# A change to a kernel

A Trainium2 kernel in raw Bass. Each change is traced through the code before it is run; then its result is given, and at the end why.

## The inputs

From the reference program:

~~~python
kernel_name = 'mk_gnn_preln_d2_gnn_r16_192b42'
~~~

The reference program's inputs, by name, type and shape:

~~~text
x: float32 [3125, 256]
src: int32 [100000]
dst: int32 [100000]
edge_attr_64: float32 [100000, 64]
edge_type_16: int32 [100000]
L0_gnn_W1: float32 [320, 256]
L0_gnn_b1: float32 [256]
L0_gnn_W2: float32 [256, 256]
L0_gnn_b2: float32 [256]
L0_gnn_Wg: float32 [320, 256]
L0_gnn_bg: float32 [256]
L0_gnn_gamma: float32 [256]
L0_gnn_beta: float32 [256]
L1_gnn_Wf: float32 [16, 256, 256]
L1_gnn_Wb: float32 [16, 256, 256]
L1_gnn_loop_weight: float32 [256, 256]
L1_gnn_forward_bias: float32 [256]
L1_gnn_backward_bias: float32 [256]
L1_gnn_self_bias: float32 [256]
~~~

## The kernel

This version passes the check below. Parts that the changes do not touch are left out, as marked.

~~~python
import concourse.bass as bass
from concourse import mybir
from contextlib import ExitStack
F32 = mybir.dt.float32
F32R = mybir.dt.float32r
I32 = mybir.dt.int32
ALU = mybir.AluOpType
ACT = mybir.ActivationFunctionType
AX = mybir.AxisListType
RMAX = bass.bass_isa.ReduceOp.max
P = 128
NODES, H, DE, RELS = 3125, 256, 64, 16
EDGES = 100000
NB = -(-NODES // P)
NPAD = NB * P
LAST = NODES - (NB - 1) * P
J = 4
SE = J * P
ST = -(-EDGES // SE)
COLS = ST * J
HK = H // P
AW = H + 2
NQ = RELS
EPS = 1e-5
NW = 15
OB = 6
SI = COLS // 8
S1 = 12
T1 = 2 * SI + NQ // 2 + 1
S2 = SI // 4 + 1
T2 = T1 + 2 * SI + 4
RG = 4
RI = P // RG
RR = COLS // RG
RP = ST // RG
GS = 4
QS = 24
# ... lines 38 to 40 left out
def gnn_program(nc, x, dst_l, src_l, typ_l, ea_t, W1, b1, W2, b2, Wg, bg, gamma, beta,
                Wrel, Wl, fbias, bbias, sbias, out):
    ptab = nc.dram_tensor("ptab", (NPAD, 2 * H), F32, kind="Internal").ap()
    proj = [nc.dram_tensor(f"proj{d}", (RELS * NPAD, H), F32, kind="Internal").ap() for d in range(2)]
    sorted1 = nc.dram_tensor("sorted1", (P, COLS), F32, kind="Internal").ap()
    sorted2 = nc.dram_tensor("sorted2", (P, COLS), F32, kind="Internal").ap()
    ctx = ExitStack()
    with ctx:
        def sb(name, shape, dt=F32):
            return ctx.enter_context(nc.sbuf_tensor(name, shape, dt))
        def pb(name, shape):
            return ctx.enter_context(nc.psum_tensor(name, shape, F32))
        def sem(name):
            return ctx.enter_context(nc.semaphore(name))
        res = sb("res", [P, NB, H])
        acc = sb("acc", [P, NB, AW])
        stats = sb("stats", [P, NB, 6])
        mv = sb("mv", [P, NB, 2])
        rstd = sb("rstd", [P, NB])
        nmr = sb("nmr", [P, NB])
        inv = sb("inv", [P, NB])
        eps_t = sb("eps_t", [P, 1])
        ones_c = sb("ones_c", [P, 1])
        ws = sb("ws", [P, 2, 2, 2 * H], F32R)
        w2s = ws[:, 0, :, :].rearrange("p c (k f) -> p c k f", k=HK)
        wbs = ws[:, 1, :, :]
        bias_k = sb("bias_k", [P, 2, H], F32R)
        ones_k = sb("ones_k", [P, P], F32R)
        fbias_b = sb("fbias_b", [P, H])
        some = sb("some", [P, NB])
        brow = sb("brow", [1, 2 * H])
        ones_row = sb("ones_row", [1, P])
        gamma_b = sb("gamma_b", [P, H])
        beta_b = sb("beta_b", [P, H])
        sbias_b = sb("sbias_b", [P, H])
        ident = sb("ident", [P, P])
        iota = sb("iota", [P, P])
        base = sb("base", [P, NB])
        dst_f = sb("dst_f", [P, COLS])
        src_f = sb("src_f", [P, COLS])
        row_src = sb("row_src", [P, COLS], I32)
        src_t = sb("src_t", [P, COLS], I32)
        key = sb("key", [P, COLS])
        srt = sb("srt", [P, COLS])
        row_dst = sb("row_dst", [P, COLS], I32)
# ... lines 86 to 90 left out
        fa = sb("fa", [P, 10240])
        pbuf = fa[:, 0:4096].rearrange("p (a j f) -> p a j f", a=2, j=J)
        gate = fa[:, 4096:6144].rearrange("p (a j f) -> p a j f", a=2, j=J)
        ea = fa[:, 8192:9216].rearrange("p (a e) -> p a e", a=2)
        dst_i, typ_i = (fa[:, n * COLS:(n + 1) * COLS].bitcast(I32) for n in range(2))
        wbraw = fa[:, 2400:2912]
        tstage = fa[:, 3072:4096].rearrange("p (a f) -> p a f", a=2)
        scr = [fa[:, 4096 + n * COLS:4096 + (n + 1) * COLS] for n in range(4)]
        w2raw = fa[:, 7232:7744]
        hTt = fa[:, 8192:8704].rearrange("p (a k n) -> p a k n", a=2, k=HK)
        wtop = fa[:, 9216:10240].rearrange("p (k f) -> p k f", k=HK)
        bias_raw = fa[0:2, 8704:8704 + 2 * H].rearrange("p (d f) -> p d f", d=2)
        gbuf = fa[:, 0:GS * J * AW].rearrange("p (a j f) -> p a j f", a=GS, j=J)
        pstage = [fa[:, 4224 + n * 512:4736 + n * 512].rearrange("p (r f) -> p r f", r=2) for n in range(5)]
        wlraw = fa[:, 7232:7744]
        src_blk = fa[:, 7232:7232 + COLS]
# ... lines 107 to 111 left out
        hr = sb("hr", [P, 16896], F32R)
        uT = hr[:, 0:4096].rearrange("p (a c k e) -> p a c k e", a=2, c=2, k=HK)
        eas = hr[:, 4096:5120].rearrange("p (a e) -> p a e", a=2)
        msg = hr[:, 5120:9216].rearrange("p (a c j f) -> p a c j f", a=2, c=2, j=J)
        onehot0 = hr[:, 9216:9216 + 3 * SE].rearrange("p (a j n) -> p a j n", a=3, j=J)
        hT = hr[:, 0:12800].rearrange("p (c k n) -> p c k n", c=2, k=HK)
        wsp = hr[:, 12800:16896].rearrange("p (a c k f) -> p a c k f", a=2, c=2, k=HK)
        slot_iota, slot_base = srt[:, 0:P].bitcast(I32), srt[:, P:P + NB].bitcast(I32)
        PARTS = ((1, 0), (0, 1), (0, 0))
        pu = pb("pu", [P, HK, SE])
        pg = pb("pg", [P, J, H])
        pc = pb("pc", [P, J, H])
        pa = pb("pa", [P, 2, SE])
        pslots = [pu[:, 0, :], pu[:, 1, :], pg[:, 0:2, :].rearrange("p j f -> p (j f)"),
                  pg[:, 2:4, :].rearrange("p j f -> p (j f)"), pc[:, 0:2, :].rearrange("p j f -> p (j f)")]
        s_memset = sem("s_memset")
        s_x = sem("s_x")
        s_xlast = sem("s_xlast")
        s_idx = sem("s_idx")
        s_w = sem("s_w")
        s_xzero = sem("s_xzero")
        s_dve = sem("s_dve")
        s_pool = sem("s_pool")
        s_go = sem("s_go")
        s_var = [sem(f"s_var{k}") for k in range(3)]
        s_std = [sem(f"s_std{k}") for k in range(3)]
        s_norm = [sem(f"s_norm{k}") for k in range(3)]
# ... lines 139 to 145 left out
        s_wlo = sem("s_wlo")
        s_h = [sem(f"s_h{k}") for k in range(3)]
        s_tr = [sem(f"s_tr{k}") for k in range(2)]
        s_hT = [sem(f"s_hT{k}") for k in range(2)]
        s_tab = sem("s_tab")
        s_tabc = sem("s_tabc")
        s_tabst = [sem(f"s_tabst{k}") for k in range(2)]
        s_wmm = [sem(f"s_wmm{k}") for k in range(2)]
        s_wall = [sem(f"s_wall{k}") for k in range(2)]
        s_win = [sem(f"s_win{k}") for k in range(2)]
        s_ready = sem("s_ready")
        s_sort = sem("s_sort")
        s_step = sem("s_step")
# ... lines 159 to 193 left out
        def past(s, n):
            return not isinstance(s, int) or s >= n
        def evacuate(eng, copy, q, b):
            n = b % 5
            eng.wait_ge(s_proj, NB * q + b + 1)
            if b >= 5:
                eng.wait_ge(s_pst[n], 16 * (5 * q + b // 5))
            elif past(q, 1):
                eng.wait_ge(s_pst[n], 16 * 5 * q)
            copy(pstage[n].rearrange("p r f -> p (r f)"), pslots[n]).then_inc(s_pev[n], 1)
        def supertiles(eng):
            yield 0, 0, 0
            yield 1, 1, 0
            with eng.Fori(0, ST // 2 - 1) as i:
                yield 2 * i + 2, 0, i + 1
                yield 2 * i + 3, 1, i + 1
        def windows_of(eng, k, s, n):
            _, words = nc.values_load_multi_w_load_instructions(
                win[k][0:1, bass.ds(s, n)], engines=(eng.engine,), min_val=0, max_val=(1 << 24) - 1,
                skip_runtime_bounds_check_because="the program packs them")
            return [(bounded(eng, w & 31), bounded(eng, (w >> 5) & 31), (w >> 10) & 0x3FFF) for w in words]
        def bounded(eng, v):
            return eng.snap(nc.s_assert_within(v, 0, NB - 1, skip_runtime_bounds_check_because="they are blocks' numbers"))
        def quads(eng):
            for n in range(GS):
                yield n, n, 0
            with eng.Fori(1, ST // GS) as i:
                for n in range(GS):
                    yield GS * i + n, n, i
        @block.sync
        def _(sp):
            for t, a in ((dst_i, dst_l), (src_t, src_l), (typ_i, typ_l)):
                sp.dma_start(t[:, :], a).then_inc(s_idx, 16)
            sp.dma_start(res[:, 0:NB - 1, :], x[0:(NB - 1) * P, :].rearrange("(b p) f -> p b f", p=P)).then_inc(s_x, 16)
            for n, w in enumerate((W1, Wg)):
                sp.dma_start(wtop[:, :, n * H:(n + 1) * H], w[0:H, :].rearrange("(k p) f -> p k f", p=P)).then_inc(s_w, 16)
                for h in range(2):
                    sp.dma_start(wbraw[h * DE:(h + 1) * DE, n * H:(n + 1) * H], w[H:H + DE, :]).then_inc(s_w, 16)
            sp.dma_start(w2raw.rearrange("p (k f) -> p k f", k=HK), W2.rearrange("(k p) f -> p k f", p=P)).then_inc(s_w, 16)
            sp.dma_start(brow[:, 0:H], b1).then_inc(s_w, 16)
            sp.dma_start(brow[:, H:2 * H], bg).then_inc(s_w, 16)
            for d, bias in enumerate((b2, bbias)):
                sp.dma_start(bias_raw[:, d, :], bias.to_broadcast([2, H])).then_inc(s_w, 16)
            for t, a in ((gamma_b, gamma), (beta_b, beta), (sbias_b, sbias), (fbias_b, fbias)):
                sp.dma_start(t[:, :], a.to_broadcast([P, H])).then_inc(s_w, 16)
            sp.wait_ge(s_xzero, 1)
            sp.dma_start(res[0:LAST, NB - 1, :], x[(NB - 1) * P:NODES, :]).then_inc(s_xlast, 16)
            for b in range(NB):
                sp.wait_ge(s_tabc, b + 1)
                sp.dma_start(ptab[b * P:(b + 1) * P, :], tstage[:, b % 2, :]).then_inc(s_tabst[b % 2], 16)
            sp.wait_ge(s_tab, NB)
            sp.wait_ge(s_ready, 1)
            for s, par, pair in supertiles(sp):
                if past(s, 2):
                    sp.wait_ge(s_eal, s - 1)
                for h in range(2):
# ... lines 250 to 253 left out
            def load_weights(q, par):
                for kk in range(HK):
                    sp.dma_start(wraw[:, par, kk, :, :],
                                 wv[bass.ds(q, 1), :, kk, :, :].rearrange("q p r f -> (q p) r f")).then_inc(s_wrel[par], 16)
            def store_projections(q, d):
                for b in range(NB):
                    n = b % 5
                    sp.wait_ge(s_pev[n], 5 * q + b // 5 + 1)
                    sp.dma_start(pv[d][bass.ds(q - d * (NQ // 2), 1), :, b, :, :].rearrange("q p r f -> (q p) r f"),
                                 pstage[n]).then_inc(s_pst[n], 16)
            def relations(i, d, last=False):
                for u in range(2):
                    q = 2 * i + u
                    store_projections(q, d)
                    if not last:
                        sp.wait_ge(s_wlo, q + 1)
                        load_weights(q + 2, u)
# ... lines 271 to 273 left out
            sp.wait_ge(s_add[0], ST)
            sp.dma_start(wlraw.rearrange("p (k f) -> p k f", k=HK), Wl.rearrange("(k p) f -> p k f", p=P)).then_inc(s_w2, 16)
            with sp.Fori(0, NQ // 4) as i:
                relations(i, 0)
# ... lines 278 to 297 left out
            for b in range(0, NB - 1, OB):
                sp.wait_ge(s_final, b + OB)
                sp.dma_start(out[b * P:(b + OB) * P, :].rearrange("(b p) f -> p b f", p=P), res[:, b:b + OB, :]).then_inc(s_out, 16)
            sp.wait_ge(s_final, NB)
            sp.dma_start(out[(NB - 1) * P:NODES, :], res[0:LAST, NB - 1, :]).then_inc(s_out, 16)
            sp.wait_ge(s_out, 16 * ((NB - 1) // OB + 1))
        @block.gpsimd
        def _(pool):
            nc.gpsimd.iota(slot_iota, pattern=[[1, P]], base=0, channel_multiplier=0)
            nc.gpsimd.iota(slot_base, pattern=[[P, NB]], base=0, channel_multiplier=0)
            nc.gpsimd.memset(ident[:, :], 0.0)
            nc.gpsimd.memset(ones_row[:, :], 1.0).then_inc(s_pool, 1)
            pool.wait_ge(s_pool, 1)
            nc.gpsimd.affine_select(out=ident[:, :], in_=ident[:, :], compare_op=ALU.not_equal, fill=1.0,
                                    base=0, pattern=[[-1, P]], channel_multiplier=1).then_inc(s_memset, 1)
            def reduce_windows(k):
                pool.wait_ge(s_wmm[k], 1)
                nc.gpsimd.partition_all_reduce(wall[k].rearrange("p a s -> p (a s)"),
                                               wred.rearrange("p a s -> p (a s)"), P, RMAX).then_inc(s_wall[k], 1)
            for k in range(3):
                for c, more in ((s_xoh[k], 0), (s_xagg[k], 0), (s_xadd[k], 1)):
                    pool.sem_inc(c, NB + more)
            reduce_windows(0)
            for k in range(2):
                pool.wait_ge(s_tabst[k], 16 * ((NB + 1 - k) // 2))
            pool.wait_ge(s_ready, 1)
            for s, n, rnd in quads(pool):
                if past(s, 2):
                    pool.wait_ge(s_u, s - 1)
                    pool.wait_ge(s_gsum, s - 1)
                pool.wait_ge(s_plan, GS // 2 * rnd + n // 2 + 1)
                pool.sem_inc(s_go, 1)
                for j in range(J):
                    pool.indirect_dma_start(pbuf[:, n % 2, j, :], None, ptab[:, :],
                                            bass.IndirectOffsetOnAxis(ap=slot[:, n, j:j + 1], axis=0)
                                            ).then_inc(s_gath[0][n % 2], 16)
            pool.wait_ge(s_zero[0], 1)
            for k in (1, 2):
                if k == 2:
                    reduce_windows(1)
                for n in range(5):
                    pool.wait_ge(s_pst[n], 16 * 5 * (NQ // 2) * k)
                for s, n, rnd in quads(pool):
                    if past(s, GS):
                        pool.wait_ge(s_add[k], s - GS + 1)
                    elif k == 2:
                        pool.wait_ge(s_add[1], ST)
                    pool.wait_ge(s_rows, (k - 1) * (ST // 2) + GS // 2 * rnd + n // 2 + 1)
                    pool.sem_inc(s_go, 1)
                    for j in range(J):
                        pool.indirect_dma_start(gbuf[:, n, j, 0:H], None, proj[k - 1][:, :],
                                                bass.IndirectOffsetOnAxis(ap=gslot[:, n, j:j + 1], axis=0)
                                                ).then_inc(s_gath[k][n], 16)
        @block.scalar
        def _(act):
            def sqrt_var(k):
                act.wait_ge(s_var[k], 1)
                nc.scalar.activation(rstd[:, :], mv[:, :, 1], ACT.Sqrt, bias=eps_t[:, 0:1]).then_inc(s_std[k], 1)
            def normalise(k, b, src, func):
                if b == 0:
                    act.wait_ge(s_norm[k], 1)
                nc.scalar.activation(acc[:, b, 0:H], src[:, b, 0:H], func, bias=nmr[:, b:b + 1],
                                     scale=rstd[:, b:b + 1]).then_inc(s_h[k], 1)
            sqrt_var(0)
            for b in range(NB):
                normalise(0, b, res, ACT.Relu)
            for b in range(NB):
                act.wait_ge(s_tab, b + 1)
                if b >= 2:
                    act.wait_ge(s_tabst[b % 2], 16 * (b // 2))
                nc.scalar.activation(tstage[:, b % 2, :], pu[:, b % 2, :], ACT.Copy).then_inc(s_tabc, 1)
            def features_high(s, par, pair):
                act.wait_ge(s_ea[par], 32 * (pair + 1))
                if past(s, 2):
                    act.wait_ge(s_u, s - 1)
                    act.wait_ge(s_g, s - 1)
                nc.scalar.copy(eas[:, par, :], ea[:, par, :]).then_inc(s_eah, 1)
            def relu_high(s, par):
                act.wait_ge(s_u, s + 1)
                if past(s, 2):
                    act.wait_ge(s_core, s - 1)
                for k in range(HK):
                    last = nc.scalar.activation(uT[:, par, 0, k, :], pu[:, k, :], ACT.Relu)
                last.then_inc(s_relu, 1)
            def gates(s, par):
                act.wait_ge(s_gsum, s + 1)
                nc.scalar.activation(gate[:, par, :, :], gate[:, par, :, :], ACT.Sigmoid).then_inc(s_gate, 1)
            def messages_high(s, par):
                act.wait_ge(s_msg, s + 1)
                if past(s, 2):
                    act.wait_ge(s_add[0], s - 1)
                nc.scalar.copy(msg[:, par, 0, :, :], gate[:, par, :, :]).then_inc(s_mhi, 1)
            def take_plan(s, n):
                nc.scalar.copy(slot[:, n:n + 2, :].rearrange("p a c -> p (a c)"),
                               src_t[:, bass.ds(J * s, 2 * J)]).then_inc(s_plan, 1)
            def l0_quad(r, first=False, last=False):
                for u in range(GS):
                    if u == 0:
# ... lines 396 to 416 left out
            def transposed_high(b):
                act.wait_ge(s_tr[1], b + 1)
                nc.scalar.copy(hT[:, 0, :, b * P:(b + 1) * P],
                               pa[:, b % 2, 0:H].rearrange("p (k n) -> p k n", k=HK)).then_inc(s_hhi, 1)
# ... lines 421 to 425 left out
            def relations(i, next_i, every=False):
                for u in range(2):
                    if next_i is True or u == 0:
                        weights_high(2 * i + u + 1, 1 - u, i + u)
                    for b in range(NB):
                        if every or b % 5 % 2 == 0:
                            evacuate(act, nc.scalar.copy, 2 * i + u, b)
            def weights_high(q, par, half):
                act.wait_ge(s_wrel[par], 16 * HK * (half + 1))
                if past(q, 2):
                    act.wait_ge(s_proj, NB * (q - 1))
                nc.scalar.copy(wsp[:, par, 0, :, :].rearrange("p k f -> p (k f)"),
                               wraw[:, par, :, :, :].rearrange("p k r f -> p (k r f)")).then_inc(s_whi, 1)
# ... lines 439 to 445 left out
            for b in range(NB):
                act.wait_ge(s_mean, b + 1)
                nc.scalar.copy(acc[:, b, :], iota[:, 0:1].to_broadcast([P, AW])).then_inc(s_zero[1], 1)
        @block.tensor
        def _(pe):
            def transposes(k, b):
                pe.wait_ge(s_h[2 * k], b + 1)
                if b >= 2:
                    pe.wait_ge(s_hT[k], b - 1)
                for kk in range(HK):
                    last = nc.tensor.transpose(pa[:, b % 2, kk * P:(kk + 1) * P], acc[:, b, kk * P:(kk + 1) * P], ident[:, :])
                last.then_inc(s_tr[k], 1)
            def table(b):
                pe.wait_ge(s_hT[0], b + 1)
                if b >= 2:
                    pe.wait_ge(s_tabc, b - 1)
                for kk in range(HK):
                    nc.tensor.matmul(pu[:, b % 2, :], hTt[:, b % 2, kk, :], wtop[:, kk, :], start=(kk == 0), stop=False)
                nc.tensor.matmul(pu[:, b % 2, :], ones_row[:, :], brow[:, :], start=False, stop=True).then_inc(s_tab, 1)
            def own(b):
                pe.wait_ge(s_hT[1], b + 1)
                if b >= 2:
                    pe.wait_ge(s_selfadd, b - 1)
                for n, (a, c) in enumerate(PARTS):
                    for kk in range(HK):
                        last = nc.tensor.matmul(pu[:, b % 2, 0:H], hT[:, a, kk, b * P:(b + 1) * P], w2s[:, c, kk, :],
                                                start=(n == kk == 0), stop=(n == 2 and kk == HK - 1))
                last.then_inc(s_self, 1)
            pe.wait_ge(s_memset, 1)
            transposes(0, 0)
            pe.wait_ge(s_w, 16 * NW)
            for b in range(NB):
                if b + 1 < NB:
                    transposes(0, b + 1)
                table(b)
            pe.wait_ge(s_tabc, NB)
            pe.wait_ge(s_ready, 1)
            def edge_products(s, par, pair):
# ... lines 484 to 515 left out
            def products(k, bank, at, parts, width):
                keys = onehot if k else onehot0
                todo = [(j, rows) for rows in parts for j in range(J)]
                for n, (j, rows) in enumerate(todo):
                    last = nc.tensor.matmul(pa[:, bank, 0:width], keys[:, at, j, :], rows[:, j, :],
                                            start=(n == 0), stop=(n == len(todo) - 1))
                return last
# ... lines 523 to 537 left out
            def sum_messages(s, par, w):
                sum_edges(0, s, par, [msg[:, par, c, :, :] for c in (1, 0)], (s_mlo, s + 1), H, w)
            def sum_messages_further(par, w):
                sum_further(0, par, [msg[:, par, c, :, :] for c in (1, 0)], H, w)
            def sum_projections(k, s, n, rnd, w):
                sum_edges(k, s, n % 2, [gbuf[:, n, :, :]], (s_gath[k][n], 16 * J * (rnd + 1)), AW, w)
                sum_further(k, n % 2, [gbuf[:, n, :, :]], AW, w)
# ... lines 545 to 583 left out
            def forward_relations(i):
                for u in range(2):
                    pe.wait_ge(s_wlo, 2 * i + u + 1)
                    for b in range(NB):
                        project(2 * i + u, u, b, 0)
# ... lines 589 to 604 left out
            pe.wait_ge(s_add[1], ST)
            pe.wait_ge(s_win[1], 1)
            for s, n, rnd in quads(pe):
                if n == 0:
# ... lines 609 to 611 left out
        def _(dve):
            n_link = [0]
            def link(ins):
                n_link[0] += 1
                ins.then_inc(s_dve, 1)
                dve.wait_ge(s_dve, n_link[0])
            def ln_statistics(k, src):
                for b in range(NB):
                    last = nc.vector.bn_stats(stats[:, b, :], src[:, b, 0:H])
                link(last)
                for b in range(NB):
                    last = nc.vector.bn_aggr(mv[:, b, :], stats[:, b, :])
                last.then_inc(s_var[k], 1)
                dve.wait_ge(s_std[k], 1)
                link(nc.vector.reciprocal(rstd[:, :], rstd[:, :]))
                nc.vector.scalar_tensor_tensor(out=nmr[:, :], in0=mv[:, :, 0], scalar=-1.0, in1=rstd[:, :],
                                               op0=ALU.mult, op1=ALU.mult).then_inc(s_norm[k], 1)
            def evacuate_hT(k, b):
                dve.wait_ge(s_tr[k], b + 1)
                pt = pa[:, b % 2, 0:H].rearrange("p (k n) -> p k n", k=HK)
                if k == 0:
                    if b >= 2:
                        dve.wait_ge(s_tab, b - 1)
                    nc.vector.tensor_copy(hTt[:, b % 2, :, :], pt).then_inc(s_hT[k], 1)
                else:
                    cols = slice(b * P, (b + 1) * P)
                    dve.wait_ge(s_hhi, b + 1)
                    nc.vector.tensor_tensor(hT[:, 1, :, cols], pt, hT[:, 0, :, cols], ALU.subtract).then_inc(s_hT[k], 1)
            def add_own(b):
                dve.wait_ge(s_self, b + 1)
                last = nc.vector.scalar_tensor_tensor(out=res[:, b, :], in0=pu[:, b % 2, 0:H], scalar=2.0,
                                                      in1=res[:, b, :], op0=ALU.mult, op1=ALU.add)
                last.then_inc(s_selfadd, 1)
            def window_extremes(k, blk):
                v = blk.rearrange("p (s j) -> p s j", j=J)
                nc.vector.tensor_reduce(wred[:, 0, :], v, AX.X, ALU.max)
                link(nc.vector.tensor_reduce(wred[:, 1, :], v, AX.X, ALU.min))
                nc.vector.tensor_scalar(wred[:, 1, :], wred[:, 1, :], -1.0, None, ALU.mult).then_inc(s_wmm[k], 1)
            def windows(k):
                dve.wait_ge(s_wall[k], 1)
                last, first_neg, extra, count = wall[k][0:1, 0, :], wall[k][0:1, 1, :], wex[k][:, 0, :], wex[k][:, 1, :]
                link(nc.vector.tensor_tensor(extra, last, first_neg, ALU.add))
                link(nc.vector.tensor_tensor_scan(count, extra, extra, float(NB), ALU.add, ALU.bypass))
                link(nc.vector.tensor_tensor(count, count, extra, ALU.subtract))
                link(nc.vector.tensor_tensor(count, count, first_neg, ALU.add))
                link(nc.vector.scalar_tensor_tensor(out=count, in0=count, scalar=32.0, in1=last, op0=ALU.mult, op1=ALU.add))
                nc.vector.scalar_tensor_tensor(out=win[k][:, :], in0=count, scalar=32.0, in1=first_neg,
                                               op0=ALU.mult, op1=ALU.subtract).then_inc(s_win[k], 1)
            nc.vector.memset(res[:, NB - 1, :], 0.0).then_inc(s_xzero, 1)
            nc.vector.memset(bias_k[:, :, :].bitcast(F32), 0.0)
            link(nc.vector.memset(ones_k[:, :].bitcast(F32), 1.0))
            nc.vector.memset(eps_t[:, :], EPS)
            link(nc.vector.memset(ones_c[:, :], 1.0))
            dve.wait_ge(s_memset, 1)
            nc.vector.tensor_copy(base[:, :], slot_base)
            link(nc.vector.tensor_copy(iota[:, :], slot_iota))
            dst_blk = row_src[:, :]
            dve.wait_ge(s_idx, 48)
            nc.vector.tensor_copy(dst_f[:, :], dst_i)
            nc.vector.tensor_copy(src_f[:, :], src_t[:, :])
            nc.vector.tensor_copy(scr[1], typ_i)
            link(nc.vector.tensor_scalar(dst_blk, dst_i, 7, None, ALU.logical_shift_right))
            nc.vector.tensor_copy(scr[0], dst_blk)
            link(nc.vector.tensor_scalar(scr[1], scr[1], float(NPAD), None, ALU.mult))
            window_extremes(0, scr[0])
            nc.vector.tensor_tensor(row_src[:, :], scr[1], src_f[:, :], ALU.add)
            nc.vector.tensor_tensor(row_dst[:, :], scr[1], dst_f[:, :], ALU.add)
            key_i = key[:, :].bitcast(I32)
            link(nc.vector.tensor_scalar(key_i, src_t[:, :], 4096, 16, ALU.bitwise_or, ALU.logical_shift_left))
            link(nc.vector.tensor_tensor(key_i, key_i, row_dst[:, :], ALU.bitwise_or))
            def split(parts, raw):
                link(nc.vector.tensor_copy(parts[0], raw))
                nc.vector.tensor_tensor(parts[1], raw, parts[0], ALU.subtract)
            def split_row(parts, raw):
                link(nc.vector.tensor_copy(parts, raw))
                link(nc.vector.tensor_tensor(raw, raw, parts, ALU.subtract))
                link(nc.vector.tensor_scalar(parts, parts, ident[0:2, 0:1], None, ALU.mult))
                link(nc.vector.scalar_tensor_tensor(out=parts, in0=raw, scalar=ident[0:2, 1:2], in1=parts,
                                                    op0=ALU.mult, op1=ALU.add))
            windows(0)
            dve.wait_ge(s_win[0], 1)
            dve.wait_ge(s_x, 16)
            dve.wait_ge(s_xlast, 16)
            ln_statistics(0, res)
            dve.wait_ge(s_w, 16 * NW)
            split([w2s[:, c, :, :].rearrange("p k f -> p (k f)") for c in range(2)], w2raw)
            split([wbs[:, c, :] for c in range(2)], wbraw)
            split_row(bias_k[0:2, :, :], bias_raw)
            for b in range(NB):
                evacuate_hT(0, b)
            nc.vector.memset(ones_c[:, :], 1.0).then_inc(s_ready, 1)
            dve.wait_ge(s_ready, 1)
            def add_gathered(s, par, pair):
                dve.wait_ge(s_g, s + 1)
                dve.wait_ge(s_gath[0][par], 16 * J * (pair + 1))
                if past(s, 2):
                    dve.wait_ge(s_mlo, s - 1)
                nc.vector.tensor_tensor(gate[:, par, :, :], pg[:, :, :], pbuf[:, par, :, H:2 * H], ALU.add).then_inc(s_gsum, 1)
            def features_low(s, par):
                dve.wait_ge(s_eah, s + 1)
                low = slice(DE, 2 * DE)
                nc.vector.tensor_tensor(eas[low, par, :], ea[low, par, :], eas[low, par, :], ALU.subtract).then_inc(s_eal, 1)
            def relu_low(s, par):
                dve.wait_ge(s_relu, s + 1)
                nc.vector.scalar_tensor_tensor(out=uT[:, par, 1, :, :], in0=pu[:, :, :], scalar=0.0, in1=uT[:, par, 0, :, :],
                                               op0=ALU.max, op1=ALU.subtract).then_inc(s_ulo, 1)
            def one_hot(k, s, par, keys, w):
                lo, hi, wx = w
                if past(s, 2):
                    dve.wait_ge(s_agg[k], s - 1)
                compare(k, par, lo, s, keys).then_inc(s_oh[k], 1)
            def compare(k, at, b, s, keys):
                nodes = iota[:, :].unsqueeze(1).to_broadcast([P, J, P])
                own_keys = keys[:, bass.ds(J * s, J)].unsqueeze(2).to_broadcast([P, J, P])
                return nc.vector.scalar_tensor_tensor(out=(onehot if k else onehot0)[:, at, :, :], in0=nodes, scalar=base[:, bass.ds(b, 1)],
                                                      in1=own_keys, op0=ALU.add, op1=ALU.is_equal)
            def messages(s, par):
                dve.wait_ge(s_core, s + 1)
                dve.wait_ge(s_gate, s + 1)
                nc.vector.tensor_tensor(gate[:, par, :, :], gate[:, par, :, :], pc[:, :, :], ALU.mult).then_inc(s_msg, 1)
            def messages_low(s, par):
                dve.wait_ge(s_mhi, s + 1)
                if past(s, 2):
                    dve.wait_ge(s_add[0], s - 1)
                nc.vector.tensor_tensor(msg[:, par, 1, :, :], gate[:, par, :, :], msg[:, par, 0, :, :],
                                        ALU.subtract).then_inc(s_mlo, 1)
            def add_sums(k, s, par, keys, width, w):
                lo, hi, wx = w
                def add_block(b):
                    dve.wait_ge(s_add[k], s + 1)
                    dve.wait_ge(s_xadd[k], wx + b)
                    dve.wait_ge(s_xagg[k], wx + b)
                    t = acc[:, bass.ds(b, 1), 0:width].rearrange("p o f -> p (o f)")
                    nc.vector.tensor_tensor(t, t, pa[:, 1 - par, 0:width], ALU.add).then_inc(s_xadd[k], 1)
# ... lines 746 to 771 left out
                def add_block(b):
                    dve.wait_ge(s_add[0], s + 1)
                    dve.wait_ge(s_xadd[0], wx + b)
                    dve.wait_ge(s_xagg[0], wx + b)
                    t = acc[:, bass.ds(b, 1), 0:H].rearrange("p o f -> p (o f)")
                    nc.vector.tensor_tensor(t, t, pa[:, 1 - par, 0:H], ALU.add).then_inc(s_xadd[0], 1)
# ... lines 778 to 793 left out
            messages_low(0, 0)
            def l0_pair(i, first=False, last=False):
                w = ([None] if first else []) + windows_of(dve, 0, 2 * i - 3 + first, 4 - first)
                for u in range(2):
# ... lines 798 to 817 left out
            add_further(ST - 2, 0, w[1])
            add_first(ST - 1, 1, w[2])
            add_further(ST - 1, 1, w[2])
            dve.wait_ge(s_xadd[0], w[2][2] + w[2][1] + 1)
            dve.wait_ge(s_add[0], ST)
            ln_statistics(1, acc)
            a, g = acc[:, :, 0:H], lambda t: t[:, :].unsqueeze(1).to_broadcast([P, NB, H])
            dve.wait_ge(s_h[1], NB)
            link(nc.vector.tensor_tensor(a, a, g(gamma_b), ALU.mult))
            link(nc.vector.tensor_tensor(a, a, g(beta_b), ALU.add))
            nc.vector.tensor_tensor(res[:, :, :], res[:, :, :], a, ALU.add).then_inc(s_x1, 1)
            dve.wait_ge(s_x1, 1)
            ln_statistics(2, res)
            dve.wait_ge(s_w2, 16)
            split([w2s[:, c, :, :].rearrange("p k f -> p (k f)") for c in range(2)], wlraw)
            nc.vector.memset(gbuf[:, :, :, H:AW], 1.0)
            link(nc.vector.memset(ones_c[:, :], 1.0))
            for b in range(NB):
                evacuate_hT(1, b)
                if b >= 1:
# ... lines 838 to 843 left out
            def weights_low(q, par):
                dve.wait_ge(s_whi, q + 1)
                nc.vector.tensor_tensor(wsp[:, par, 1, :, :].rearrange("p k f -> p (k f)"),
                                        wraw[:, par, :, :, :].rearrange("p k r f -> p (k r f)"),
                                        wsp[:, par, 0, :, :].rearrange("p k f -> p (k f)"), ALU.subtract).then_inc(s_wlo, 1)
            def sort_step(before, c):
                if not isinstance(before, int) or before > 0:
                    dve.wait_ge(s_sort, before)
                    dve.sem_inc(s_step, 1)
                top = tops[:, 8 * c:8 * c + 8]
                nc.vector.max(out=top, in_=key[:, :]).then_inc(s_sort, 1)
                dve.wait_ge(s_sort, before + 1)
                dve.sem_inc(s_step, 1)
                nc.vector.match_replace(out=key[:, :], in_to_replace=top, in_values=key[:, :], imm_value=0.0).then_inc(s_sort, 1)
            def keep_sorted(before, it, n):
                if not isinstance(it, int):
                    it = dve.snap(nc.s_assert_within(it, 0, SI - n, skip_runtime_bounds_check_because="the callers see to it"))
                dve.wait_ge(s_sort, before)
                nc.vector.tensor_copy(srt[:, bass.ds(8 * it, 8 * n)], tops[:, 0:8 * n]).then_inc(s_sort, 1)
# ... lines 863 to 869 left out
            def sort_rest():
                rest = SI - S1 * (NQ // 2)
                before = T1 - 2 * rest - 1
                for n in range(rest):
                    sort_step(before + 2 * n, n)
                keep_sorted(before + 2 * rest, SI - rest, rest)
# ... lines 876 to 889 left out
            def take_rows(k, s, n):
                table = row_src[:, :] if k == 1 else row_dst[:, :]
                if not isinstance(s, int):
                    s = dve.snap(nc.s_assert_within(s, 0, ST - 2, skip_runtime_bounds_check_because="an If sees to the last"))
                nc.vector.tensor_copy(gslot[:, n:n + 2, :].rearrange("p a j -> p (a j)"),
                                      table[:, bass.ds(J * s, 2 * J)]).then_inc(s_rows, 1)
# ... lines 896 to 975 left out
_INS = ['x', 'dst_l', 'src_l', 'typ_l', 'ea_t', 'W1', 'b1', 'W2', 'b2', 'Wg', 'bg', 'gamma', 'beta',
        'Wrel', 'Wl', 'fbias', 'bbias', 'sbias']
def kernel(**inputs):
# ... lines 979 to 981 left out
    def order(a, fill):
        a = np.asarray(a)
        full = np.full((ST * SE,) + a.shape[1:], fill, a.dtype)
        full[:EDGES] = a
        return full.reshape((ST, P, J) + a.shape[1:])
    named = {"x": inputs["x"]}
    for name, key, fill in (("dst_l", "dst", NPAD - 1), ("src_l", "src", NPAD - 1), ("typ_l", "edge_type_16", 0)):
# ... lines 989 to 996 left out
    for name, key in (("fbias", "forward_bias"), ("bbias", "backward_bias"), ("sbias", "self_bias")):
# ... lines 998 to 1000 left out
    for name in _INS:
        a = np.ascontiguousarray(named[name])
        arrays["in_" + name] = a
        args.append(nc.dram_tensor("in_" + name, a.shape, mybir.dt.from_np(a.dtype), kind="ExternalInput").ap())
    args.append(nc.dram_tensor("out_0", (NODES, H), F32, kind="ExternalOutput").ap())
# ... lines 1006 to 1009 left out
~~~

## The check

Each version is built for the chip and then run in the instruction-level simulator with its race detector on. The run must end, and the outputs must be finite and agree with the reference within bounds. A version can fail by a data race, a semaphore race, a deadlock, NaN or inf, wrong values, a read of memory that it has not written, or a refusal by the build. The simulator fills memory that was never written with NaN and refuses most reads of bytes that still belong to an earlier tile. The race detector takes semaphore waits and drains, with what follows from them, as order. Queue order serves between TensorE's matmuls and transposes, except in the row-tile case below; on another engine it does not order a compute instruction's write after an earlier compute instruction's read, whatever the distance. It also counts as data races, when nothing orders them, two engines on one PSUM bank and 32-partition quadrant, reads included; two matmuls from different row tiles of one tiling mode into one bank and quadrant; and two Pool instructions in which different Q7 cores both read or both write the same 16 partitions, the cores being counted from each operand's start partition. A wait on an engine's compute instruction covers its earlier compute instructions. Most reads of SBUF or PSUM bytes last written under another tensor's name are refused, padding included.

## Change 1, to the kernel above

~~~diff
--- before.py
+++ after.py
@@ -22,7 +22,9 @@
 AW = H + 2
 NQ = RELS
 EPS = 1e-5
-NW = 15
+NW = 11
+XA = 10
+TS = 4
 OB = 6
 SI = COLS // 8
 S1 = 12
@@ -68,8 +70,7 @@
         ones_k = sb("ones_k", [P, P], F32R)
         fbias_b = sb("fbias_b", [P, H])
         some = sb("some", [P, NB])
-        brow = sb("brow", [1, 2 * H])
-        ones_row = sb("ones_row", [1, P])
+        brow = sb("brow", [P, 2 * H])
         gamma_b = sb("gamma_b", [P, H])
         beta_b = sb("beta_b", [P, H])
         sbias_b = sb("sbias_b", [P, H])
@@ -94,10 +95,9 @@
         ea = fa[:, 8192:9216].rearrange("p (a e) -> p a e", a=2)
         dst_i, typ_i = (fa[:, n * COLS:(n + 1) * COLS].bitcast(I32) for n in range(2))
         wbraw = fa[:, 2400:2912]
-        tstage = fa[:, 3072:4096].rearrange("p (a f) -> p a f", a=2)
-        scr = [fa[:, 4096 + n * COLS:4096 + (n + 1) * COLS] for n in range(4)]
+        tstage = fa[:, 4096:4096 + TS * 512].rearrange("p (a f) -> p a f", a=TS)
+        scr = [fa[:, 1568:1568 + COLS], fa[:, 3072:3072 + COLS]]
         w2raw = fa[:, 7232:7744]
-        hTt = fa[:, 8192:8704].rearrange("p (a k n) -> p a k n", a=2, k=HK)
         wtop = fa[:, 9216:10240].rearrange("p (k f) -> p k f", k=HK)
         bias_raw = fa[0:2, 8704:8704 + 2 * H].rearrange("p (d f) -> p d f", d=2)
         gbuf = fa[:, 0:GS * J * AW].rearrange("p (a j f) -> p a j f", a=GS, j=J)
@@ -116,6 +116,8 @@
         onehot0 = hr[:, 9216:9216 + 3 * SE].rearrange("p (a j n) -> p a j n", a=3, j=J)
         hT = hr[:, 0:12800].rearrange("p (c k n) -> p c k n", c=2, k=HK)
         wsp = hr[:, 12800:16896].rearrange("p (a c k f) -> p a c k f", a=2, c=2, k=HK)
+        wtops = hr[:, 12800:14848].rearrange("p (c k f) -> p c k f", c=2, k=HK)
+        hTt = hr[:, 14848:15872].rearrange("p (a c k n) -> p a c k n", a=2, c=2, k=HK)
         slot_iota, slot_base = srt[:, 0:P].bitcast(I32), srt[:, P:P + NB].bitcast(I32)
         PARTS = ((1, 0), (0, 1), (0, 0))
         pu = pb("pu", [P, HK, SE])
@@ -125,7 +127,11 @@
         pslots = [pu[:, 0, :], pu[:, 1, :], pg[:, 0:2, :].rearrange("p j f -> p (j f)"),
                   pg[:, 2:4, :].rearrange("p j f -> p (j f)"), pc[:, 0:2, :].rearrange("p j f -> p (j f)")]
         s_memset = sem("s_memset")
-        s_x = sem("s_x")
+        s_x = [sem(f"s_xin{k}") for k in range(2)]
+        s_wt = sem("s_wt")
+        s_wthi = sem("s_wthi")
+        s_wtlo = sem("s_wtlo")
+        s_thi = sem("s_thi")
         s_xlast = sem("s_xlast")
         s_idx = sem("s_idx")
         s_w = sem("s_w")
@@ -149,7 +155,7 @@
         s_hT = [sem(f"s_hT{k}") for k in range(2)]
         s_tab = sem("s_tab")
         s_tabc = sem("s_tabc")
-        s_tabst = [sem(f"s_tabst{k}") for k in range(2)]
+        s_tabst = [sem(f"s_tabst{k}") for k in range(TS)]
         s_wmm = [sem(f"s_wmm{k}") for k in range(2)]
         s_wall = [sem(f"s_wall{k}") for k in range(2)]
         s_win = [sem(f"s_win{k}") for k in range(2)]
@@ -222,25 +228,15 @@
                     yield GS * i + n, n, i
         @block.sync
         def _(sp):
-            for t, a in ((dst_i, dst_l), (src_t, src_l), (typ_i, typ_l)):
-                sp.dma_start(t[:, :], a).then_inc(s_idx, 16)
-            sp.dma_start(res[:, 0:NB - 1, :], x[0:(NB - 1) * P, :].rearrange("(b p) f -> p b f", p=P)).then_inc(s_x, 16)
-            for n, w in enumerate((W1, Wg)):
-                sp.dma_start(wtop[:, :, n * H:(n + 1) * H], w[0:H, :].rearrange("(k p) f -> p k f", p=P)).then_inc(s_w, 16)
-                for h in range(2):
-                    sp.dma_start(wbraw[h * DE:(h + 1) * DE, n * H:(n + 1) * H], w[H:H + DE, :]).then_inc(s_w, 16)
-            sp.dma_start(w2raw.rearrange("p (k f) -> p k f", k=HK), W2.rearrange("(k p) f -> p k f", p=P)).then_inc(s_w, 16)
-            sp.dma_start(brow[:, 0:H], b1).then_inc(s_w, 16)
-            sp.dma_start(brow[:, H:2 * H], bg).then_inc(s_w, 16)
-            for d, bias in enumerate((b2, bbias)):
-                sp.dma_start(bias_raw[:, d, :], bias.to_broadcast([2, H])).then_inc(s_w, 16)
+            for c, (b0, b1_) in enumerate(((0, XA), (XA, NB - 1))):
+                sp.dma_start(res[:, b0:b1_, :], x[b0 * P:b1_ * P, :].rearrange("(b p) f -> p b f", p=P)).then_inc(s_x[c], 16)
+            sp.wait_ge(s_xzero, 1)
+            sp.dma_start(res[0:LAST, NB - 1, :], x[(NB - 1) * P:NODES, :]).then_inc(s_xlast, 16)
             for t, a in ((gamma_b, gamma), (beta_b, beta), (sbias_b, sbias), (fbias_b, fbias)):
                 sp.dma_start(t[:, :], a.to_broadcast([P, H])).then_inc(s_w, 16)
-            sp.wait_ge(s_xzero, 1)
-            sp.dma_start(res[0:LAST, NB - 1, :], x[(NB - 1) * P:NODES, :]).then_inc(s_xlast, 16)
             for b in range(NB):
                 sp.wait_ge(s_tabc, b + 1)
-                sp.dma_start(ptab[b * P:(b + 1) * P, :], tstage[:, b % 2, :]).then_inc(s_tabst[b % 2], 16)
+                sp.dma_start(ptab[b * P:(b + 1) * P, :], tstage[:, b % TS, :]).then_inc(s_tabst[b % TS], 16)
             sp.wait_ge(s_tab, NB)
             sp.wait_ge(s_ready, 1)
             for s, par, pair in supertiles(sp):
@@ -305,8 +301,7 @@
         def _(pool):
             nc.gpsimd.iota(slot_iota, pattern=[[1, P]], base=0, channel_multiplier=0)
             nc.gpsimd.iota(slot_base, pattern=[[P, NB]], base=0, channel_multiplier=0)
-            nc.gpsimd.memset(ident[:, :], 0.0)
-            nc.gpsimd.memset(ones_row[:, :], 1.0).then_inc(s_pool, 1)
+            nc.gpsimd.memset(ident[:, :], 0.0).then_inc(s_pool, 1)
             pool.wait_ge(s_pool, 1)
             nc.gpsimd.affine_select(out=ident[:, :], in_=ident[:, :], compare_op=ALU.not_equal, fill=1.0,
                                     base=0, pattern=[[-1, P]], channel_multiplier=1).then_inc(s_memset, 1)
@@ -318,8 +313,8 @@
                 for c, more in ((s_xoh[k], 0), (s_xagg[k], 0), (s_xadd[k], 1)):
                     pool.sem_inc(c, NB + more)
             reduce_windows(0)
-            for k in range(2):
-                pool.wait_ge(s_tabst[k], 16 * ((NB + 1 - k) // 2))
+            for k in range(TS):
+                pool.wait_ge(s_tabst[k], 16 * -(-(NB - k) // TS))
             pool.wait_ge(s_ready, 1)
             for s, n, rnd in quads(pool):
                 if past(s, 2):
@@ -350,22 +345,44 @@
                                                 ).then_inc(s_gath[k][n], 16)
         @block.scalar
         def _(act):
-            def sqrt_var(k):
-                act.wait_ge(s_var[k], 1)
-                nc.scalar.activation(rstd[:, :], mv[:, :, 1], ACT.Sqrt, bias=eps_t[:, 0:1]).then_inc(s_std[k], 1)
+            def sqrt_var(k, b0=0, b1_=NB):
+                act.wait_ge(s_var[k], 1 + (b0 > 0))
+                nc.scalar.activation(rstd[:, b0:b1_], mv[:, b0:b1_, 1], ACT.Sqrt, bias=eps_t[:, 0:1]).then_inc(s_std[k], 1)
             def normalise(k, b, src, func):
                 if b == 0:
                     act.wait_ge(s_norm[k], 1)
+                elif k == 0 and b == XA:
+                    act.wait_ge(s_norm[k], 2)
                 nc.scalar.activation(acc[:, b, 0:H], src[:, b, 0:H], func, bias=nmr[:, b:b + 1],
                                      scale=rstd[:, b:b + 1]).then_inc(s_h[k], 1)
-            sqrt_var(0)
+            for n, w in enumerate((W1, Wg)):
+                act.dma_start(wtop[:, :, n * H:(n + 1) * H], w[0:H, :].rearrange("(k p) f -> p k f", p=P)).then_inc(s_wt, 16)
+            for n, b in enumerate((b1, bg)):
+                act.dma_start(brow[:, n * H:(n + 1) * H], b.to_broadcast([P, H])).then_inc(s_wt, 16)
+            for t, a in ((dst_i, dst_l), (src_t, src_l), (typ_i, typ_l)):
+                act.dma_start(t[:, :], a).then_inc(s_idx, 16)
+            for n, w in enumerate((W1, Wg)):
+                for h in range(2):
+                    act.dma_start(wbraw[h * DE:(h + 1) * DE, n * H:(n + 1) * H], w[H:H + DE, :]).then_inc(s_w, 16)
+            act.dma_start(w2raw.rearrange("p (k f) -> p k f", k=HK), W2.rearrange("(k p) f -> p k f", p=P)).then_inc(s_w, 16)
+            for d, bias in enumerate((b2, bbias)):
+                act.dma_start(bias_raw[:, d, :], bias.to_broadcast([2, H])).then_inc(s_w, 16)
+            def table_high(b):
+                act.wait_ge(s_tr[0], b + 1)
+                if b >= 2:
+                    act.wait_ge(s_tab, b - 1)
+                nc.scalar.copy(hTt[:, b % 2, 0, :, :], pa[:, b % 2, 0:H].rearrange("p (k n) -> p k n", k=HK)).then_inc(s_thi, 1)
+            act.wait_ge(s_wt, 64)
+            nc.scalar.copy(wtops[:, 0, :, :], wtop).then_inc(s_wthi, 1)
+            sqrt_var(0, 0, XA)
+            normalise(0, 0, res, ACT.Relu)
+            normalise(0, 1, res, ACT.Relu)
             for b in range(NB):
-                normalise(0, b, res, ACT.Relu)
-            for b in range(NB):
-                act.wait_ge(s_tab, b + 1)
-                if b >= 2:
-                    act.wait_ge(s_tabst[b % 2], 16 * (b // 2))
-                nc.scalar.activation(tstage[:, b % 2, :], pu[:, b % 2, :], ACT.Copy).then_inc(s_tabc, 1)
+                if b == 2:
+                    sqrt_var(0, XA, NB)
+                if b + 2 < NB:
+                    normalise(0, b + 2, res, ACT.Relu)
+                table_high(b)
             def features_high(s, par, pair):
                 act.wait_ge(s_ea[par], 32 * (pair + 1))
                 if past(s, 2):
@@ -459,9 +476,11 @@
                 pe.wait_ge(s_hT[0], b + 1)
                 if b >= 2:
                     pe.wait_ge(s_tabc, b - 1)
-                for kk in range(HK):
-                    nc.tensor.matmul(pu[:, b % 2, :], hTt[:, b % 2, kk, :], wtop[:, kk, :], start=(kk == 0), stop=False)
-                nc.tensor.matmul(pu[:, b % 2, :], ones_row[:, :], brow[:, :], start=False, stop=True).then_inc(s_tab, 1)
+                for n, (a, c) in enumerate(PARTS):
+                    for kk in range(HK):
+                        last = nc.tensor.matmul(pu[:, b % 2, :], hTt[:, b % 2, a, kk, :], wtops[:, c, kk, :],
+                                                start=(n == kk == 0), stop=(n == 2 and kk == HK - 1))
+                last.then_inc(s_tab, 1)
             def own(b):
                 pe.wait_ge(s_hT[1], b + 1)
                 if b >= 2:
@@ -473,7 +492,7 @@
                 last.then_inc(s_self, 1)
             pe.wait_ge(s_memset, 1)
             transposes(0, 0)
-            pe.wait_ge(s_w, 16 * NW)
+            pe.wait_ge(s_wtlo, 1)
             for b in range(NB):
                 if b + 1 < NB:
                     transposes(0, b + 1)
@@ -615,24 +634,24 @@
                 n_link[0] += 1
                 ins.then_inc(s_dve, 1)
                 dve.wait_ge(s_dve, n_link[0])
-            def ln_statistics(k, src):
-                for b in range(NB):
+            def ln_statistics(k, src, b0=0, b1_=NB):
+                for b in range(b0, b1_):
                     last = nc.vector.bn_stats(stats[:, b, :], src[:, b, 0:H])
                 link(last)
-                for b in range(NB):
+                for b in range(b0, b1_):
                     last = nc.vector.bn_aggr(mv[:, b, :], stats[:, b, :])
                 last.then_inc(s_var[k], 1)
-                dve.wait_ge(s_std[k], 1)
-                link(nc.vector.reciprocal(rstd[:, :], rstd[:, :]))
-                nc.vector.scalar_tensor_tensor(out=nmr[:, :], in0=mv[:, :, 0], scalar=-1.0, in1=rstd[:, :],
+            def ln_scales(k, b0=0, b1_=NB):
+                dve.wait_ge(s_std[k], 1 + (b0 > 0))
+                link(nc.vector.reciprocal(rstd[:, b0:b1_], rstd[:, b0:b1_]))
+                nc.vector.scalar_tensor_tensor(out=nmr[:, b0:b1_], in0=mv[:, b0:b1_, 0], scalar=-1.0, in1=rstd[:, b0:b1_],
                                                op0=ALU.mult, op1=ALU.mult).then_inc(s_norm[k], 1)
             def evacuate_hT(k, b):
                 dve.wait_ge(s_tr[k], b + 1)
                 pt = pa[:, b % 2, 0:H].rearrange("p (k n) -> p k n", k=HK)
                 if k == 0:
-                    if b >= 2:
-                        dve.wait_ge(s_tab, b - 1)
-                    nc.vector.tensor_copy(hTt[:, b % 2, :, :], pt).then_inc(s_hT[k], 1)
+                    dve.wait_ge(s_thi, b + 1)
+                    nc.vector.tensor_tensor(hTt[:, b % 2, 1, :, :], pt, hTt[:, b % 2, 0, :, :], ALU.subtract).then_inc(s_hT[k], 1)
                 else:
                     cols = slice(b * P, (b + 1) * P)
                     dve.wait_ge(s_hhi, b + 1)
@@ -662,23 +681,6 @@
             link(nc.vector.memset(ones_k[:, :].bitcast(F32), 1.0))
             nc.vector.memset(eps_t[:, :], EPS)
             link(nc.vector.memset(ones_c[:, :], 1.0))
-            dve.wait_ge(s_memset, 1)
-            nc.vector.tensor_copy(base[:, :], slot_base)
-            link(nc.vector.tensor_copy(iota[:, :], slot_iota))
-            dst_blk = row_src[:, :]
-            dve.wait_ge(s_idx, 48)
-            nc.vector.tensor_copy(dst_f[:, :], dst_i)
-            nc.vector.tensor_copy(src_f[:, :], src_t[:, :])
-            nc.vector.tensor_copy(scr[1], typ_i)
-            link(nc.vector.tensor_scalar(dst_blk, dst_i, 7, None, ALU.logical_shift_right))
-            nc.vector.tensor_copy(scr[0], dst_blk)
-            link(nc.vector.tensor_scalar(scr[1], scr[1], float(NPAD), None, ALU.mult))
-            window_extremes(0, scr[0])
-            nc.vector.tensor_tensor(row_src[:, :], scr[1], src_f[:, :], ALU.add)
-            nc.vector.tensor_tensor(row_dst[:, :], scr[1], dst_f[:, :], ALU.add)
-            key_i = key[:, :].bitcast(I32)
-            link(nc.vector.tensor_scalar(key_i, src_t[:, :], 4096, 16, ALU.bitwise_or, ALU.logical_shift_left))
-            link(nc.vector.tensor_tensor(key_i, key_i, row_dst[:, :], ALU.bitwise_or))
             def split(parts, raw):
                 link(nc.vector.tensor_copy(parts[0], raw))
                 nc.vector.tensor_tensor(parts[1], raw, parts[0], ALU.subtract)
@@ -688,17 +690,65 @@
                 link(nc.vector.tensor_scalar(parts, parts, ident[0:2, 0:1], None, ALU.mult))
                 link(nc.vector.scalar_tensor_tensor(out=parts, in0=raw, scalar=ident[0:2, 1:2], in1=parts,
                                                     op0=ALU.mult, op1=ALU.add))
-            windows(0)
-            dve.wait_ge(s_win[0], 1)
-            dve.wait_ge(s_x, 16)
+            def store_table(b):
+                dve.wait_ge(s_tab, b + 1)
+                if b >= TS:
+                    dve.wait_ge(s_tabst[b % TS], 16 * (b // TS))
+                nc.vector.tensor_tensor(tstage[:, b % TS, :], pu[:, b % 2, :], brow[:, :], ALU.add).then_inc(s_tabc, 1)
+            dst_blk, key_i = row_src[:, :], key[:, :].bitcast(I32)
+            def edge_blocks():
+                dve.wait_ge(s_memset, 1)
+                nc.vector.tensor_copy(base[:, :], slot_base)
+                link(nc.vector.tensor_copy(iota[:, :], slot_iota))
+                dve.wait_ge(s_idx, 48)
+                link(nc.vector.tensor_scalar(dst_blk, dst_i, 7, None, ALU.logical_shift_right))
+                nc.vector.tensor_copy(scr[0], dst_blk)
+                link(nc.vector.tensor_copy(dst_f[:, :], dst_i))
+            def edge_tables():
+                nc.vector.tensor_copy(src_f[:, :], src_t[:, :])
+                link(nc.vector.tensor_copy(scr[1], typ_i))
+                link(nc.vector.tensor_scalar(scr[1], scr[1], float(NPAD), None, ALU.mult))
+            def edge_rows():
+                nc.vector.tensor_tensor(row_src[:, :], scr[1], src_f[:, :], ALU.add)
+                link(nc.vector.tensor_tensor(row_dst[:, :], scr[1], dst_f[:, :], ALU.add))
+            def edge_keys():
+                link(nc.vector.tensor_scalar(key_i, src_t[:, :], 4096, 16, ALU.bitwise_or, ALU.logical_shift_left))
+                link(nc.vector.tensor_tensor(key_i, key_i, row_dst[:, :], ALU.bitwise_or))
+            dve.wait_ge(s_x[0], 16)
+            ln_statistics(0, res, 0, XA)
+            ln_scales(0, 0, XA)
+            dve.wait_ge(s_wthi, 1)
+            nc.vector.tensor_tensor(wtops[:, 1, :, :], wtop, wtops[:, 0, :, :], ALU.subtract).then_inc(s_wtlo, 1)
+            dve.wait_ge(s_x[1], 16)
             dve.wait_ge(s_xlast, 16)
-            ln_statistics(0, res)
-            dve.wait_ge(s_w, 16 * NW)
-            split([w2s[:, c, :, :].rearrange("p k f -> p (k f)") for c in range(2)], w2raw)
-            split([wbs[:, c, :] for c in range(2)], wbraw)
-            split_row(bias_k[0:2, :, :], bias_raw)
+            ln_statistics(0, res, XA, NB)
             for b in range(NB):
                 evacuate_hT(0, b)
+                if b >= 1:
+                    store_table(b - 1)
+                if b == 3:
+                    ln_scales(0, XA, NB)
+                elif b == 5:
+                    edge_blocks()
+                elif b == 7:
+                    window_extremes(0, scr[0])
+                elif b == 9:
+                    edge_tables()
+                elif b == 11:
+                    edge_rows()
+                elif b == 13:
+                    edge_keys()
+                elif b == 15:
+                    windows(0)
+                elif b == 17:
+                    dve.wait_ge(s_w, 16 * NW)
+                    split([wbs[:, c, :] for c in range(2)], wbraw)
+                elif b == 19:
+                    split([w2s[:, c, :, :].rearrange("p k f -> p (k f)") for c in range(2)], w2raw)
+                elif b == 21:
+                    split_row(bias_k[0:2, :, :], bias_raw)
+            store_table(NB - 1)
+            dve.wait_ge(s_win[0], 1)
             nc.vector.memset(ones_c[:, :], 1.0).then_inc(s_ready, 1)
             dve.wait_ge(s_ready, 1)
             def add_gathered(s, par, pair):
@@ -821,6 +871,7 @@
             dve.wait_ge(s_xadd[0], w[2][2] + w[2][1] + 1)
             dve.wait_ge(s_add[0], ST)
             ln_statistics(1, acc)
+            ln_scales(1)
             a, g = acc[:, :, 0:H], lambda t: t[:, :].unsqueeze(1).to_broadcast([P, NB, H])
             dve.wait_ge(s_h[1], NB)
             link(nc.vector.tensor_tensor(a, a, g(gamma_b), ALU.mult))
@@ -828,6 +879,7 @@
             nc.vector.tensor_tensor(res[:, :, :], res[:, :, :], a, ALU.add).then_inc(s_x1, 1)
             dve.wait_ge(s_x1, 1)
             ln_statistics(2, res)
+            ln_scales(2)
             dve.wait_ge(s_w2, 16)
             split([w2s[:, c, :, :].rearrange("p k f -> p (k f)") for c in range(2)], wlraw)
             nc.vector.memset(gbuf[:, :, :, H:AW], 1.0)
~~~

### Trace

1. Hunks, in order.
- Constants: `NW` 15 to 11, new `XA = 10`, `TS = 4`.
- Tensors: `brow` becomes `[P, 2*H]`, `ones_row` goes.
- Views of `fa`: `tstage` is 4 slots at 4096:6144, `scr` is 1568:2352 and 3072:3856, and the old `hTt` goes.
- Views of `hr` (F32R): `wtops` 12800:14848, `hTt` 14848:15872.
- Semaphores: `s_x` becomes a pair, `s_tabst` becomes four, and `s_wt`, `s_wthi`, `s_wtlo`, `s_thi` are new.
- SP: x arrives in two parts, most weight loads leave, and the stores use `b % TS`.
- Pool: one memset goes, and the waits cover four store semaphores.
- ACT: issues loads, splits LayerNorm 0, and copies the high halves.
- PE: `table` uses three-part products and waits on `s_wtlo`.
- DVE: statistics are split from scales, evacuation takes the low half, `store_table` is new, and edge preparation is spread through the block loop.

2. Space. The library reserves `[1, N]` rows on all partitions, so `brow` keeps its 2048 bytes per partition. `ones_row` frees 512. Nothing grows in SBUF.

3. Overlaps in `fa`, with COLS = 196*4 = 784. `dst_i` is 0:784, `typ_i` 784:1568, `scr[0]` 1568:2352, `wbraw` 2400:2912, `scr[1]` 3072:3856, `tstage` 4096:6144, `w2raw` 7232:7744, `bias_raw` 8704:9216, `wtop` 9216:10240. All are disjoint. In `hr`, `onehot0` ends at 10752 and `hTt` at 15872 of 16896.

4. Load counts. On `s_w`: SP 4, then ACT 4 for `wbraw`, 1 for `w2raw`, 2 for `bias_raw`, which is 11 = `NW`. On `s_wt`: two `wtop` and two `brow`, so `act.wait_ge(s_wt, 64)` is the full count. On `s_idx`: 3, against 48. Each wait takes the full sum, so partial DMA increments cannot satisfy it. The two x parts have separate semaphores. ACT may issue plain HWDGE copies, as the Trainium skill on DMA states.

5. Weight split. ACT copies `wtop` into `wtops[:, 0]`. DVE waits `s_wthi` 1, subtracts, and increments `s_wtlo`. PE waits `s_wtlo`, which covers both halves. DVE's later read of `brow` follows from `s_wthi`, since ACT had waited for 64. Shapes are [P,2,512] on both sides, and fp32 minus F32R into F32R is the form `split` uses.

6. LayerNorm 0. DVE waits `s_x[0]`, aggregates blocks 0 to 9, and `s_var[0]` is 1. ACT writes `rstd[:, 0:10]`, `s_std[0]` is 1; DVE writes `nmr[:, 0:10]`, `s_norm[0]` is 1. Then the remaining x loads are awaited, blocks 10 to 24 are aggregated, and `s_var[0]` is 2. ACT at b = 2 waits for 2 and writes `rstd[:, 10:25]`. DVE after `store_table(2)` runs `ln_scales(0, XA, NB)` with a wait for 2. ACT normalises block 10 at b = 8, behind `s_norm[0]` 2.
Can the second part touch bytes the first is still reading? The column ranges 0:10 and 10:25 are disjoint in `stats`, `mv`, `rstd` and `nmr`. Each semaphore has a single engine raising it. For k = 1 and 2 the defaults give the whole range and wait 1, and both `ln_scales` calls were added.

7. Does the handshake lock up? PE goes tr0, tr1, tab0, tr2, tab1. ACT goes norm0, norm1, norm2, high0, norm3, high1, sqrt, norm4, high2. DVE goes evac0, evac1, store0, evac2, store1, evac3, store2, scales.
`evac(3)` needs tr3, which PE issues before tab2, plus high3, whose ACT predecessors need only `s_var` 2, already raised. `store(2)` needs tab2, which needs `s_hT` 3 and `s_tabc` 1: both done. Scales need `s_std` 2 from ACT's b = 2. ACT at b = 8 needs `s_norm` 2, raised at DVE's b = 3. At b = 24 no tr25 exists, and `store_table(24)` follows the loop. No cycle appears.

8. PSUM bank `pa[:, b % 2]`. PE writes; ACT reads after `s_tr[0]` b+1; DVE reads after `s_thi` b+1, so ACT is out first. The write for b+2 waits `s_hT[0]` b+1, behind both reads. The Trainium skill on PSUM makes ACT beside DVE on one bank and quadrant a collision; `dve.wait_ge(s_thi, b + 1)` prevents it. Bank `pu[:, b % 2]`: DVE reads after `s_tab` b+1, and PE returns at b+2 with `s_tabc` b+1.

9. `hTt` slot b % 2. ACT overwrites half 0 at b after `s_tab` b-1, so table(b-2) has read both halves. Table(b-2) itself waited on DVE's subtraction, so DVE's read of half 0 is also past. DVE's write of half 1 follows through `s_thi`. Is table(b)'s read of ACT's half covered? `s_hT[0]` comes from DVE after it waited on ACT.

10. `tstage` slots. Block 4 reuses slot 0 with `s_tabst[0]` 16; block 24 waits 96, the six stores of 0, 4, ..., 20. The final counts by `-(-(NB - k) // TS)` are 7, 6, 6, 6, matching blocks 0 to 24. `gate` lies on these bytes, but its first visible writer is `add_gathered`, behind `s_gath[0]`, raised by gathers that Pool issues after all four waits.

11. Edge preparation. At b = 5 `s_memset` and `s_idx` are awaited; `dst_blk` is linked before `scr[0]` reads it, and the `dst_f` link covers `scr[0]`, `base` and `iota`. At b = 7 `window_extremes` reads `scr[0]`. At b = 9 `scr[1]` is linked twice, and `src_f` is covered. At b = 11 `row_src` overwrites `dst_blk`, whose reader is behind the `dst_f` link. At b = 13 the key steps are linked, after `row_dst`. `windows(0)` at b = 15 waits `s_wall`; Pool reduces before it waits on any table store, so the order is safe. `split_row` reads `ident` at b = 21, after `s_memset`.

12. Waits that moved. PE lost `s_w`, but its later weight reads stand behind `s_ready`, after DVE's wait at b = 17. ACT's `take_plan` reads `src_t` with no `s_idx` wait in the printed lines. The last `table_high(24)` waits `s_tab` 23; table(22) waited on DVE's evacuation 22, after block 5's `s_idx` wait. That closes it. Pool's `s_pool` now sits on the `ident` memset, before the in-place select.

13. Values and rules. PARTS gives low×high, high×low, high×high into one 512-column fp32 bank, starting only on the first. Dropping low×low is tiny. Bias is added once, in fp32, on DVE, with one PSUM operand. The shape of `b1` is set in omitted lines; its former copy into a one-row target fits a broadcast like that of `gamma`. Other views of `fa` and the bodies of `l0_quad` and `l0_pair` are left out and not guessed.

14. Weighing. No printed line gives a race, cycle, stale read or illegal operand. The riskiest new access is DVE's read of `pa` beside ACT's read of the same bank, closed by `dve.wait_ge(s_thi, b + 1)`. The next is `tstage` under `gate`, closed by Pool's four waits. The forecast is that the version will pass, with the residue in the omitted views.

Verdict before the run: it passes the check (chance of passing: 84 in 100).

### Result

The version passed the check. It also gave the right result on a Trainium2 chip.

## Why change 1 passed

A near version deadlocked:

~~~text
DeadlockException: Deadlock detected!
simulate(): machine quiescent with 20 timeline(s) still parked — deadlock:
  Core 0: DVE waits for ACT, ACT waits for PE, PE waits for DVE.
  The program has branches, so an instruction said to be still to come may never run.
  Core 0: DVE is stuck at I-8440 (Reciprocal, kernel.py:645): s_std0 (Sem117) is 1 and must be >= 2. ACT I-1648 (Activation, kernel.py:350) would add 1, but comes 17 instructions after
~~~

From that version to this one (the hunks that bear on the fault; 3 others are left out):

~~~diff
--- before.py
+++ after.py
@@ -379,5 +379,5 @@
             normalise(0, 1, res, ACT.Relu)
             for b in range(NB):
-                if b + 2 == XA:
+                if b == 2:
                     sqrt_var(0, XA, NB)
                 if b + 2 < NB:
@@ -642,4 +642,5 @@
                     last = nc.vector.bn_aggr(mv[:, b, :], stats[:, b, :])
                 last.then_inc(s_var[k], 1)
+            def ln_scales(k, b0=0, b1_=NB):
                 dve.wait_ge(s_std[k], 1 + (b0 > 0))
                 link(nc.vector.reciprocal(rstd[:, b0:b1_], rstd[:, b0:b1_]))
@@ -725,22 +727,24 @@
                 if b >= 1:
                     store_table(b - 1)
-                if b == 2:
+                if b == 3:
+                    ln_scales(0, XA, NB)
+                elif b == 5:
                     edge_blocks()
-                elif b == 4:
+                elif b == 7:
                     window_extremes(0, scr[0])
-                elif b == 6:
+                elif b == 9:
                     edge_tables()
-                elif b == 8:
+                elif b == 11:
                     edge_rows()
-                elif b == 10:
+                elif b == 13:
                     edge_keys()
-                elif b == 12:
+                elif b == 15:
                     windows(0)
-                elif b == 14:
+                elif b == 17:
                     dve.wait_ge(s_w, 16 * NW)
                     split([wbs[:, c, :] for c in range(2)], wbraw)
-                elif b == 16:
+                elif b == 19:
                     split([w2s[:, c, :, :].rearrange("p k f -> p (k f)") for c in range(2)], w2raw)
-                elif b == 18:
+                elif b == 21:
                     split_row(bias_k[0:2, :, :], bias_raw)
             store_table(NB - 1)
~~~

The easiest place to break it is the second `sqrt_var(0, XA, NB)`, inside a loop that already depends on DVE.

In the near version `ln_statistics` itself waited on `s_std[k]`. Its second call therefore needed `s_std[0]` at 2 before DVE ran any `evacuate_hT`. ACT issued that Sqrt only at `b + 2 == XA`, that is b = 8. Before it stands `table_high(2)`, which waits for `s_tr[0]` 3 and then `s_tab` 1. PE issues that third transpose only after `table(0)`, and `table(0)` waits for `s_hT[0]` 1, which comes from DVE. The message shows this cycle: DVE at the Reciprocal with `s_std0` at 1, needing 2, with the ACT Activation that would add 1 still to come. The exact ACT and PE waits are likely, as they are not printed.

Here `if b == 2:` puts the Sqrt before `table_high(2)`, so it stands only behind `table_high(0)` and `table_high(1)`, which need no evacuation, and it waits for `s_var[0]` 2. DVE raises that before its loop. The split-off `ln_scales(0, XA, NB)` runs after evacuations 0 to 3 and `store_table(2)`. ACT waits for `s_norm[0]` 2 only at block `XA`, at b = 8. Moving the scales to b = 3 with the Sqrt left at b = 8 would still lock by the same count (not run). The deciding rule comes from the code: each engine meets its waits in queue order, and these must form no cycle.

The trace in hindsight. The deciding step is 7. It interleaves PE, ACT and DVE, puts the Sqrt before `high2`, and finds `s_var` 2 already raised and `s_norm` 2 raised at DVE's b = 3. Recounted, these hold, as do the 11 loads on `s_w`, the final store counts 7, 6, 6, 6, and the 96 awaited at block 24. One clause of step 7 is too narrow: the ACT predecessors of `high3` need more than `s_var` 2, since `table_high(2)` also waits for `s_tr[0]` 3 and `s_tab` 1. Both are met once DVE has done evacuation 0, so the step's conclusion stands. Steps 13 and 14 leave doubts on omitted lines: the shape of `b1`, other views of `fa`, and the bodies of `l0_quad` and `l0_pair`. The pass settles these for the check, and the chip run gave the right result. Step 14 ranks the `pa` access as riskiest, while the near run failed at the handshake of step 7.

To carry over. When a one-shot statistics handshake is split and its second half moves into a pipelined block loop, list each engine's waits in queue order and check that the producer's increment stands before its first wait that needs the stalled consumer.
